# Graph attention layer with two layer norms and a GELU feed-forward

A Trainium2 kernel in raw Bass, and a series of changes to it. Each change is traced through the code, then its result is given.

The kernel normalises and projects all nodes first, then walks the nodes in groups of 512 rows, where the pool loads adjacency chunks, the vector engine clamps them, the tensor engine transposes and accumulates them, and the scalar engine marks score signs. Attention is split into a positive and a negative branch, summed in two PSUM accumulators, and each group's residual, second norm and feed-forward run interleaved with the next group's attention. If `wide` is non-zero, every engine then enters a dense second pass that recomputes attention with a row maximum. All buffers are fixed, some of them used in rings of two or four, and explicit semaphores with counted waits order every engine and every DMA.

## The inputs

The reference program's inputs, by name, type and shape:

~~~text
x: float32 [8192, 256]
adj: int32 [8192, 8192]
L0_gnn_W: float32 [256, 32]
L0_gnn_a: float32 [64, 1]
L0_gnn_fc_w: float32 [256, 32]
L0_gnn_fc_b: float32 [256]
L0_gnn_ln1_g: float32 [256]
L0_gnn_ln1_b: float32 [256]
L0_gnn_ln2_g: float32 [256]
L0_gnn_ln2_b: float32 [256]
L0_gnn_fc1_w: float32 [512, 256]
L0_gnn_fc1_b: float32 [512]
L0_gnn_fc2_w: float32 [256, 512]
L0_gnn_fc2_b: float32 [256]
~~~

## The kernel

This version passes the check below.

~~~python
from contextlib import ExitStack
import concourse.bass as bass
from concourse import mybir
F32 = mybir.dt.float32
BF16 = mybir.dt.bfloat16
ALU = mybir.AluOpType
ACT = mybir.ActivationFunctionType
AX_X = mybir.AxisListType.X
RMAX = bass.bass_isa.ReduceOp.max
P = 128
ALPHA = 0.2
EPS = 1e-5
PARTS = 3
WIDE = -1.0
MASKED = -9e15
STEEP = 2.0 ** 40
def build_gat(nc, x, adj, w, w_t, a_pair, fc_t, fc_b, ln1_gb, ln2_gb, fc1_t, fc1_b, fc2_t, fc2_b, out):
    N, DIM = x.shape
    F = w.shape[1]
    FO = F + 1
    HID = fc1_t.shape[1]
    KC = DIM // P
    HC = HID // P
    JB = N // P
    ROWS = 512
    RB = ROWS // P
    GROUPS = N // ROWS
    UNIT = 4
    UNITS = JB // UNIT
    CHUNKS = UNITS // 2
    CCOLS = N // CHUNKS
    X_RING = 4
    RING = 4
    AHEAD = RING - 1
    W3 = PARTS * FO
    CONSTS = 6
    CONSTS_ALL = CONSTS + PARTS + 2
    NODE_STEPS = 6
    ATT_STEPS = 8
    BAT = 16
    x_v = x.rearrange("(n p) d -> p n d", p=P)
    adj_v = adj.rearrange("(n p) j -> p n j", p=P)
    out_v = out.rearrange("(n p) d -> p n d", p=P)
    with ExitStack() as ctx:
        def sb(name, shape, dt=F32):
            return ctx.enter_context(nc.sbuf_tensor(name, shape, dt))
        def pb(name, shape, dt=F32):
            return ctx.enter_context(nc.psum_tensor(name, shape, dt))
        def sem(name):
            return ctx.enter_context(nc.semaphore(name))
        w_aug = sb("w_aug", [P, KC, F + 2])
        w_tr = sb("w_tr", [F, DIM])
        a_sd = sb("a_sd", [F, 2])
        fc_sb = sb("fc_sb", [F, DIM])
        fcb_row = sb("fcb_row", [P, DIM])
        fc2b_row = sb("fc2b_row", [P, DIM])
        ln1 = sb("ln1", [P, 2, KC])
        ln2 = sb("ln2", [P, 2, KC])
        fc1_sb = sb("fc1_sb", [P, KC, HID])
        fc1b = sb("fc1b", [P, HC])
        fc2_sb = sb("fc2_sb", [P, HC, DIM])
        ident = sb("ident", [P, P])
        identb = sb("identb", [P, P], BF16)
        ones_n = sb("ones_n", [P, P])
        fold3 = sb("fold3", [W3, FO])
        minus_half = sb("minus_half", [P, RB])
        eps = sb("eps", [P, RB])
        scratch = sb("scratch", [P, 1])
        f_dst_range = sb("f_dst_range", [P, 1])
        wide = sb("wide", [P, 1])
        wh = sb("wh", [P, JB, FO])
        sd = sb("sd", [P, 2, JB])
        s_rows = sb("s_rows", [P, N])
        s_now = sb("s_now", [P, ROWS])
        s_turned = sb("s_turned", [JB, P])
        steep_d = sb("steep_d", [P, JB])
        edge = sb("edge", [P, 2])
        edge_all = sb("edge_all", [P, 2])
        d_shift = sb("d_shift", [P, JB])
        s_top = sb("s_top", [P, JB])
        s_guard = sb("s_guard", [P, JB])
        row_args = sb("row_args", [P, 2, JB])
        row_scale = sb("row_scale", [P, 2, JB])
        col_scale = sb("col_scale", [P, 2, JB])
        wh_sum = sb("wh_sum", [P, F])
        mean_row = sb("mean_row", [P, F])
        vals = [sb(f"vals{k}", [P, JB, W3], BF16) for k in range(2)]
        cut = [sb(f"cut{k}", [P, BAT, FO]) for k in range(2)]
        masks = [sb(f"masks{k}", [P, RB, CCOLS], BF16) for k in range(RING)]
        above = [sb(f"above{k}", [P, UNIT, ROWS], BF16) for k in range(2)]
        pos = [sb(f"pos{k}", [P, UNIT, ROWS], BF16) for k in range(2)]
        neg = [sb(f"neg{k}", [P, UNIT, ROWS], BF16) for k in range(2)]
        sums = sb("sums", [W3, 2, ROWS])
        scaled = [sb(f"scaled{k}", [P, RB, FO]) for k in range(2)]
        total = sb("total", [P, RB, FO])
        lonely = sb("lonely", [P, RB])
        lonely_mean = sb("lonely_mean", [P, RB, F])
        denom = sb("denom", [P, RB])
        inv_denom = sb("inv_denom", [P, RB])
        numer = sb("numer", [P, RB, F])
        att = sb("att", [P, RB, F])
        att_t = sb("att_t", [F, ROWS])
        x_in = [sb(f"x_in{k}", [P, RB, DIM]) for k in range(2)]
        x_fcb = x_in[1]
        x_mid = sb("x_mid", [P, RB, DIM])
        x_fc2b = sb("x_fc2b", [P, RB, DIM])
        h_n = sb("h_n", [P, RB, DIM])
        h_t = sb("h_t", [P, KC, ROWS])
        act_t = sb("act_t", [P, HC, ROWS])
        y_out = sb("y_out", [P, RB, DIM])
        stats = [sb(f"stats{k}", [P, RB, 6]) for k in range(2)]
        mean_var = [sb(f"mean_var{k}", [P, RB, 2]) for k in range(2)]
        var_eps = sb("var_eps", [P, RB])
        rstd = [sb(f"rstd{k}", [P, RB]) for k in range(2)]
        flipped = [pb(f"flipped{k}", [P, UNIT, ROWS], BF16) for k in range(2)]
        acc = [pb(f"acc{k}", [P, ROWS]) for k in range(2)]
        tail = [pb(f"tail{k}", [P, ROWS]) for k in range(2)]
        pre_x = [x_in[0], x_in[1], x_mid, x_fc2b]
        pre_h = [h_n[:], y_out[:]]
        pre_t = [h_t[:], act_t[:, 0:KC, :]]
        spare = flipped[0][:].rearrange("p j r -> p (j r)").bitcast(F32)
        pre_tail = [[tail[c][:] for c in range(KC)], [spare[:, c * ROWS:(c + 1) * ROWS] for c in range(KC)]]
        DENSE_COLS = 2 * ROWS
        DENSE_STEPS = N // DENSE_COLS
        HALF = N // 2
        dense_adj = [masks[k][:].rearrange("p r c -> p (r c)") for k in range(2)]
        scores = pos[0][:].rearrange("p j r -> p (j r)").bitcast(F32)
        ceiling = neg[0][:].rearrange("p j r -> p (j r)").bitcast(F32)
        weights_t = above[0][:].rearrange("p j r -> p (j r)").bitcast(F32)
        d_rows = s_rows
        dense_s = sb("dense_s", [P, 1])
        dense_tops = sb("dense_tops", [P, DENSE_STEPS])
        dense_top = sb("dense_top", [P, 1])
        s_dram = nc.dram_tensor("s_dram", [1, N], F32).ap()
        w_landed = sem("w_landed")
        gb_landed = sem("gb_landed")
        tail_w_landed = sem("tail_w_landed")
        x_landed = [sem(f"x_landed{k}") for k in range(X_RING)]
        consts = sem("consts")
        wa_ready = sem("wa_ready")
        wa_saved = sem("wa_saved")
        stat_step = sem("stat_step")
        stats_done = sem("stats_done")
        rstd_step = sem("rstd_step")
        rstd_done = sem("rstd_done")
        normed = sem("normed")
        h_flipped = sem("h_flipped")
        h_t_done = sem("h_t_done")
        projected = sem("projected")
        nodes_saved = sem("nodes_saved")
        s_flipped = sem("s_flipped")
        s_turned_ready = sem("s_turned_ready")
        s_written = sem("s_written")
        s_landed = [sem("s_landed_first"), sem("s_landed_rest")]
        node_step = sem("node_step")
        edges_local = sem("edges_local")
        edges_done = sem("edges_done")
        scales_ready = sem("scales_ready")
        wh_summed = sem("wh_summed")
        mean_ready = sem("mean_ready")
        mean_saved = sem("mean_saved")
        cut_step = sem("cut_step")
        vals_ready = sem("vals_ready")
        adj_landed = [sem(f"adj_landed{k}") for k in range(RING)]
        mask_ready = sem("mask_ready")
        chunk_flipped = sem("chunk_flipped")
        unit_flipped = sem("unit_flipped")
        rows_taken = sem("rows_taken")
        above_ready = sem("above_ready")
        pos_ready = sem("pos_ready")
        neg_ready = sem("neg_ready")
        unit_added = sem("unit_added")
        sums_saved = sem("sums_saved")
        folded = sem("folded")
        att_step = sem("att_step")
        att_flipped = sem("att_flipped")
        att_t_ready = sem("att_t_ready")
        proj_ready = sem("proj_ready")
        x_fcb_ready = sem("x_fcb_ready")
        x_mid_ready = sem("x_mid_ready")
        stats2_step = sem("stats2_step")
        stats2_done = sem("stats2_done")
        rstd2_step = sem("rstd2_step")
        rstd2_done = sem("rstd2_done")
        x_fc2b_ready = sem("x_fc2b_ready")
        normed2 = sem("normed2")
        h2_flipped = sem("h2_flipped")
        h2_t_done = sem("h2_t_done")
        fc1_ready = sem("fc1_ready")
        gelu_done = sem("gelu_done")
        fc2_ready = sem("fc2_ready")
        y_ready = sem("y_ready")
        y_stored = sem("y_stored")
        x2_landed = sem("x2_landed")
        wide_ready = sem("wide_ready")
        d_flipped = sem("d_flipped")
        d_turned_ready = sem("d_turned_ready")
        d_written = sem("d_written")
        d_landed = sem("d_landed")
        dense_landed = sem("dense_landed")
        dense_step = sem("dense_step")
        dense_scores = sem("dense_scores")
        dense_exps = sem("dense_exps")
        dense_flipped = sem("dense_flipped")
        dense_copied = sem("dense_copied")
        dense_added = sem("dense_added")
        def over_groups(eng, body):
            body(0, first=True)
            with eng.Fori(1, GROUPS - 1) as g:
                body(g)
            body(GROUPS - 1, last=True)
        def over_turns(eng, body):
            body(0, first=True)
            with eng.Fori(1, GROUPS // X_RING - 1) as i:
                body(i)
            body(GROUPS // X_RING - 1, last=True)
        def if_wide(eng):
            eng.wait_ge(wide_ready, 1)
            return eng.If(eng.value_load(wide[0:1, 0:1].bitcast(mybir.dt.int32)) != 0)
        block = ctx.enter_context(nc.Block())
        @block.sync
        def _(sp):
            def load_x(to, n):
                return sp.dma_start(to[:], x_v[:, bass.ds(n * RB, RB), :])
            load_x(pre_x[0], 0).then_inc(x_landed[0], 16)
            sp.dma_start(w_aug[:, :, 0:F], w.rearrange("(c p) f -> p c f", p=P)).then_inc(w_landed, 16)
            sp.dma_start(w_tr[:], w_t).then_inc(w_landed, 16)
            sp.dma_start(a_sd[:], a_pair).then_inc(w_landed, 16)
            for k in range(1, X_RING):
                load_x(pre_x[k], k).then_inc(x_landed[k], 16)
            sp.dma_start(ln1[:], ln1_gb).then_inc(gb_landed, 16)
            sp.dma_start(ln2[:], ln2_gb).then_inc(gb_landed, 16)
            sp.dma_start(fc1b[:], fc1_b).then_inc(gb_landed, 16)
            sp.dma_start(fc_sb[:], fc_t).then_inc(tail_w_landed, 16)
            sp.dma_start(fc1_sb[:], fc1_t.rearrange("(c p) h -> p c h", p=P)).then_inc(tail_w_landed, 16)
            sp.dma_start(fc2_sb[:], fc2_t.rearrange("(c p) d -> p c d", p=P)).then_inc(tail_w_landed, 16)
            sp.dma_start(fcb_row[:], fc_b.to_broadcast([P, DIM])).then_inc(tail_w_landed, 16)
            sp.dma_start(fc2b_row[:], fc2_b.to_broadcast([P, DIM])).then_inc(tail_w_landed, 16)
            with sp.Fori(1, GROUPS // X_RING) as i:
                for k in range(X_RING):
                    sp.wait_ge(normed, (i - 1) * X_RING + k + 1)
                    load_x(pre_x[k], i * X_RING + k).then_inc(x_landed[k], 16)
            def store(q, part, at):
                half = RB // 2
                sp.wait_ge(y_ready, q * 2 + part + 1)
                sp.dma_start(out_v[:, bass.ds(at * RB + part * half, half), :],
                             y_out[:, part * half:(part + 1) * half, :]).then_inc(y_stored, 16)
            def finish(q, at, first=False):
                if not first:
                    sp.wait_ge(x_fcb_ready, q)
                    sp.wait_ge(y_stored, q * 2 * 16)
                load_x(x_in[0], at).then_inc(x2_landed, 16)
                store(q, 0, at)
                store(q, 1, at)
            sp.wait_ge(s_turned_ready, 1)
            sp.dma_start(s_dram.rearrange("a (b p) -> (a b) p", p=P), s_turned[:]).then_inc(s_written, 16)
            sp.wait_ge(s_written, 16)
            for k, at in enumerate((slice(0, ROWS), slice(ROWS, N))):
                sp.dma_start(s_rows[:, at], s_dram[:, at].to_broadcast([P, at.stop - at.start]))\
                    .then_inc(s_landed[k], 16)
            finish(0, 0, first=True)
            with sp.Fori(1, GROUPS) as q:
                finish(q, q)
            sp.wait_ge(y_stored, 16 * 2 * GROUPS)
            with if_wide(sp):
                sp.wait_ge(d_turned_ready, 1)
                sp.dma_start(s_dram.rearrange("a (b p) -> (a b) p", p=P), s_turned[:]).then_inc(d_written, 16)
                sp.wait_ge(d_written, 16)
                sp.wait_ge(rows_taken, GROUPS)
                sp.dma_start(d_rows[:], s_dram.to_broadcast([P, N])).then_inc(d_landed, 16)
                with sp.Fori(0, GROUPS) as g:
                    finish(GROUPS + g, g)
                sp.wait_ge(y_stored, 16 * 4 * GROUPS)
        @block.gpsimd
        def _(pool):
            def load_chunk(g, c):
                pool.dma_start(masks[c % RING][:], adj_v[:, bass.ds(g * RB, RB), c * CCOLS:(c + 1) * CCOLS])\
                    .then_inc(adj_landed[c % RING], 16)
            for c in range(AHEAD):
                load_chunk(0, c)
            nc.gpsimd.memset(ident[:], 0.0).then_inc(consts, 1)
            nc.gpsimd.memset(fold3[:], 0.0).then_inc(consts, 1)
            nc.gpsimd.memset(minus_half[:], -0.5).then_inc(consts, 1)
            nc.gpsimd.memset(eps[:], EPS).then_inc(consts, 1)
            nc.gpsimd.memset(wh[:], 1.0).then_inc(consts, 1)
            nc.gpsimd.memset(ones_n[:], 1.0 / N).then_inc(consts, 1)
            pool.wait_ge(consts, CONSTS)
            nc.gpsimd.affine_select(out=ident[:], in_=ident[:], compare_op=ALU.not_equal, fill=1.0,
                                    base=0, pattern=[[-1, P]], channel_multiplier=1).then_inc(consts, 1)
            for part in range(PARTS):
                nc.gpsimd.affine_select(out=fold3[:], in_=fold3[:], compare_op=ALU.not_equal, fill=1.0,
                                        base=-part * FO, pattern=[[-1, FO]], channel_multiplier=1)\
                    .then_inc(consts, 1)
                pool.wait_ge(consts, CONSTS + 2 + part)
            nc.gpsimd.tensor_copy(identb[:], ident[:]).then_inc(consts, 1)
            def inverse_deviation(step, base, mv, to, done):
                nc.gpsimd.tensor_tensor(var_eps[:], mv[:, :, 1], eps[:], ALU.add).then_inc(step, 1)
                pool.wait_ge(step, base + 1)
                nc.gpsimd.tensor_tensor(to[:], var_eps[:], minus_half[:], ALU.pow).then_inc(done, 1)
                pool.wait_ge(done, base + 1)
            with pool.Fori(0, GROUPS // X_RING) as i:
                for k in range(X_RING):
                    t = i * X_RING + k
                    pool.wait_ge(stats_done, t + 1)
                    inverse_deviation(rstd_step, t, mean_var[k % 2], rstd[k % 2], rstd_done)
            pool.wait_ge(edges_local, 2)
            nc.gpsimd.partition_all_reduce(edge_all[:], edge[:], P, RMAX).then_inc(edges_done, 1)
            pool.wait_ge(tail_w_landed, 5 * 16)
            def body(g, first=False, last=False):
                q = g - 1
                for c in range(CHUNKS):
                    if not (last and c + AHEAD >= CHUNKS):
                        if not (first and c == 0):
                            pool.wait_ge(chunk_flipped, g * CHUNKS + c)
                        ahead = c + AHEAD
                        load_chunk(g + ahead // CHUNKS, ahead % CHUNKS)
                    if not first:
                        finish_rows(q, c)
            def finish_rows(q, c):
                if c == 0:
                    pool.wait_ge(x2_landed, 16 * (q + 1))
                    nc.gpsimd.tensor_tensor(x_fcb[:], x_in[0][:],
                                            fcb_row[:].unsqueeze(1).to_broadcast([P, RB, DIM]),
                                            ALU.add).then_inc(x_fcb_ready, 1)
                if c == 2:
                    pool.wait_ge(stats2_done, q + 1)
                    inverse_deviation(rstd2_step, q, mean_var[0], rstd[0], rstd2_done)
                    pool.wait_ge(x_mid_ready, q + 1)
                    nc.gpsimd.tensor_tensor(x_fc2b[:], x_mid[:],
                                            fc2b_row[:].unsqueeze(1).to_broadcast([P, RB, DIM]),
                                            ALU.add).then_inc(x_fc2b_ready, 1)
            over_groups(pool, body)
            for c in range(CHUNKS):
                finish_rows(GROUPS - 1, c)
            with if_wide(pool):
                pool.wait_ge(chunk_flipped, GROUPS * CHUNKS)
                with pool.Fori(0, GROUPS) as g:
                    with pool.Fori(0, RB) as r:
                        n = g * RB + r
                        pool.wait_ge(att_step, GROUPS * ATT_STEPS + n * (ATT_STEPS // RB))
                        for k in range(2):
                            pool.dma_start(dense_adj[k], adj_v[:, n, k * HALF:(k + 1) * HALF])\
                                .then_inc(dense_landed, 16)
                    for c in range(CHUNKS):
                        finish_rows(GROUPS + g, c)
        def affine_flip(to, got, gb, ready):
            for c in range(KC):
                last = nc.scalar.activation(to[:, c, :], got[c], ACT.Identity,
                                            bias=gb[:, 1, c:c + 1], scale=gb[:, 0, c:c + 1])
            last.then_inc(ready, 1)
        @block.scalar
        def _(act):
            act.wait_ge(gb_landed, 3 * 16)
            act.wait_ge(wa_ready, 1)
            for c in range(KC):
                last = nc.scalar.activation(w_aug[:, c, F:F + 2], acc[1][:, 2 * c:2 * c + 2], ACT.Copy)
            last.then_inc(wa_saved, 1)
            def save_nodes(t, k):
                got = acc[k][:, 0:RB * (F + 2)].rearrange("p (r f) -> p r f", r=RB)
                nc.scalar.activation(wh[:, bass.ds(t * RB, RB), 0:F], got[:, :, 0:F], ACT.Copy)
                nc.scalar.activation(sd[:, :, bass.ds(t * RB, RB)],
                                     got[:, :, F:F + 2].rearrange("p r k -> p k r"), ACT.Copy)\
                    .then_inc(nodes_saved, 1)
            act.wait_ge(consts, CONSTS_ALL)
            def turn(i, first=False, last=False):
                for k in range(X_RING):
                    t = i * X_RING + k
                    if not (first and k == 0):
                        act.wait_ge(projected, t)
                    act.wait_ge(h_flipped, t + 1)
                    affine_flip(pre_t[k % 2], pre_tail[k % 2], ln1, h_t_done)
                    if not (first and k == 0):
                        save_nodes(t - 1, (k - 1) % 2)
            over_turns(act, turn)
            act.wait_ge(projected, GROUPS)
            save_nodes(GROUPS - 1, 1)
            act.wait_ge(s_flipped, 1)
            nc.scalar.activation(s_turned[:], tail[1][0:JB, 0:P], ACT.Copy).then_inc(s_turned_ready, 1)
            act.wait_ge(node_step, NODE_STEPS)
            nc.scalar.activation(col_scale[:, 0, :], d_shift[:], ACT.Exp)
            nc.scalar.activation(col_scale[:, 1, :], d_shift[:], ACT.Exp, scale=ALPHA)
            nc.scalar.activation(row_scale[:], row_args[:], ACT.Exp).then_inc(scales_ready, 1)
            nc.scalar.preload_act_table(ACT.Gelu)
            def mark(g, u):
                for j in range(UNIT):
                    jb = u * UNIT + j
                    last = nc.scalar.activation(above[u % 2][:, j, :], s_now[:],
                                                ACT.Relu, bias=steep_d[:, jb:jb + 1])
                last.then_inc(above_ready, 1)
            def finish_rows(q, u):
                if u == 0:
                    act.wait_ge(unit_added, (q + 1) * UNITS)
                    for k in range(2):
                        last = nc.scalar.activation(sums[:, k, :], acc[k][0:W3, :], ACT.Copy)
                    last.then_inc(sums_saved, 1)
                if u == 3:
                    act.wait_ge(att_flipped, q + 1)
                    nc.scalar.activation(att_t[:], tail[1][0:F, :], ACT.Copy).then_inc(att_t_ready, 1)
                if u == 7:
                    act.wait_ge(h2_flipped, q + 1)
                    affine_flip(h_t, [t[:] for t in tail], ln2, h2_t_done)
                if 8 <= u < 8 + HC:
                    m = u - 8
                    act.wait_ge(fc1_ready, q * HC + m + 1)
                    nc.scalar.activation(act_t[:, m, :], tail[m % 2][:], ACT.Gelu,
                                         bias=fc1b[:, m:m + 1]).then_inc(gelu_done, 1)
            def body(g, first=False, last=False):
                for u in range(UNITS):
                    if not (last and u == UNITS - 1):
                        if u == UNITS - 1:
                            act.wait_ge(rows_taken, g + 2)
                        if not (first and u == 0):
                            act.wait_ge(pos_ready, g * UNITS + u)
                        nxt = u + 1
                        mark(g + nxt // UNITS, nxt % UNITS)
                    if not first:
                        finish_rows(g - 1, u)
            act.wait_ge(rows_taken, 1)
            mark(0, 0)
            over_groups(act, body)
            for u in range(UNITS):
                finish_rows(GROUPS - 1, u)
            with if_wide(act):
                act.wait_ge(s_written, 16)
                act.wait_ge(d_flipped, 1)
                nc.scalar.activation(s_turned[:], tail[1][0:JB, 0:P], ACT.Copy).then_inc(d_turned_ready, 1)
                with act.Fori(0, GROUPS) as g:
                    with act.Fori(0, RB) as r:
                        with act.Fori(0, DENSE_STEPS) as c:
                            K = (g * RB + r) * DENSE_STEPS + c
                            act.wait_ge(dense_scores, K + 1)
                            nc.scalar.activation(scores, scores, ACT.Exp, bias=dense_top[:])\
                                .then_inc(dense_exps, 1)
                            act.wait_ge(dense_flipped, K + 1)
                            for k in range(2):
                                last = nc.scalar.activation(weights_t[:, k * ROWS:(k + 1) * ROWS],
                                                            tail[k][:], ACT.Copy)
                            last.then_inc(dense_copied, 1)
                    for u in range(1, UNITS):
                        finish_rows(GROUPS + g, u)
        @block.tensor
        def _(pe):
            pe.wait_ge(w_landed, 3 * 16)
            for c in range(KC):
                last = nc.tensor.matmul(acc[1][:, 2 * c:2 * c + 2], w_tr[:, c * P:(c + 1) * P], a_sd[:],
                                        start=True, stop=True)
            last.then_inc(wa_ready, 1)
            pe.wait_ge(consts, CONSTS_ALL)
            pe.wait_ge(wa_saved, 1)
            def flip_rows(rows, to, done):
                for c in range(KC):
                    for r in range(RB):
                        last = nc.tensor.transpose(to[c][:, r * P:(r + 1) * P],
                                                   rows[:, r, c * P:(c + 1) * P], ident[:])
                last.then_inc(done, 1)
            def flip_group(t, k, free=None):
                pe.wait_ge(normed, t + 1)
                if free is not None:
                    pe.wait_ge(h_t_done, free)
                flip_rows(pre_h[k], pre_tail[k], h_flipped)
            def project(t, k, free=None):
                pe.wait_ge(h_t_done, t + 1)
                if free is not None:
                    pe.wait_ge(nodes_saved, free)
                for r in range(RB):
                    for c in range(KC):
                        last = nc.tensor.matmul(acc[k][:, r * (F + 2):(r + 1) * (F + 2)],
                                                pre_t[k][:, c, r * P:(r + 1) * P], w_aug[:, c, :],
                                                start=(c == 0), stop=(c == KC - 1))
                last.then_inc(projected, 1)
            def turn(i, first=False, last=False):
                for k in range(X_RING):
                    t = i * X_RING + k
                    if not (last and k == X_RING - 1):
                        flip_group(t + 1, (k + 1) % 2, None if first and k == 0 else t)
                    project(t, k % 2, None if first and k < 2 else t - 1)
            flip_group(0, 0)
            over_turns(pe, turn)
            pe.wait_ge(nodes_saved, GROUPS)
            nc.tensor.transpose(tail[1][0:JB, 0:P], sd[:, 0, :], ident[:]).then_inc(s_flipped, 1)
            pe.wait_ge(wh_summed, 1)
            nc.tensor.matmul(tail[0][:, 0:F], ones_n[:], wh_sum[:], start=True, stop=True).then_inc(mean_ready, 1)
            pe.wait_ge(mean_saved, 1)
            def flip(g, u):
                c = u // 2
                if u % 2 == 0:
                    pe.wait_ge(mask_ready, g * CHUNKS + c + 1)
                for j in range(UNIT):
                    col = (u % 2 * UNIT + j) * P
                    for r in range(RB):
                        last = nc.tensor.transpose(flipped[u % 2][:, j, r * P:(r + 1) * P],
                                                   masks[c % RING][:, r, col:col + P], identb[:])
                last.then_inc(unit_flipped, 1)
                if u % 2:
                    pe.wait_ge(unit_flipped, g * UNITS + u + 1)
                    pe.sem_inc(chunk_flipped, 1)
            def add(g, u):
                for k, side, ready in ((0, pos, pos_ready), (1, neg, neg_ready)):
                    pe.wait_ge(ready, g * UNITS + u + 1)
                    for j in range(UNIT):
                        jb = u * UNIT + j
                        last = nc.tensor.matmul(acc[k][0:W3, :], vals[k][:, jb, :], side[u % 2][:, j, :],
                                                start=(jb == 0), stop=(jb == JB - 1))
                last.then_inc(unit_added, 1)
            def finish_rows(q, u):
                if u == 1:
                    pe.wait_ge(sums_saved, q + 1)
                    for r in range(RB):
                        for k in range(2):
                            last = nc.tensor.matmul(tail[0][:, (2 * r + k) * FO:(2 * r + k + 1) * FO],
                                                    sums[:, k, r * P:(r + 1) * P], fold3[:],
                                                    start=True, stop=True)
                    last.then_inc(folded, 1)
                if u == 3:
                    pe.wait_ge(att_step, (q + 1) * ATT_STEPS)
                    for r in range(RB):
                        last = nc.tensor.transpose(tail[1][0:F, r * P:(r + 1) * P], att[:, r, :], ident[:])
                    last.then_inc(att_flipped, 1)
                if u == 4:
                    pe.wait_ge(att_t_ready, q + 1)
                    for r in range(RB):
                        last = nc.tensor.matmul(tail[r // 2][:, r % 2 * DIM:(r % 2 + 1) * DIM],
                                                att_t[:, r * P:(r + 1) * P], fc_sb[:], start=True, stop=True)
                    last.then_inc(proj_ready, 1)
                if u == 7:
                    pe.wait_ge(normed2, q + 1)
                    flip_rows(h_n, tail, h2_flipped)
                if 8 <= u < 8 + HC:
                    m = u - 8
                    pe.wait_ge(h2_t_done, q + 1)
                    if m >= 2:
                        pe.wait_ge(gelu_done, q * HC + m - 1)
                    for c in range(KC):
                        last = nc.tensor.matmul(tail[m % 2][:], fc1_sb[:, c, m * P:(m + 1) * P], h_t[:, c, :],
                                                start=(c == 0), stop=(c == KC - 1))
                    last.then_inc(fc1_ready, 1)
                if 12 <= u < 15:
                    pe.wait_ge(gelu_done, (q + 1) * HC)
                    for r in ((0,), (1,), (2, 3))[u - 12]:
                        for m in range(HC):
                            last = nc.tensor.matmul(tail[r // 2][:, r % 2 * DIM:(r % 2 + 1) * DIM],
                                                    act_t[:, m, r * P:(r + 1) * P], fc2_sb[:, m, :],
                                                    start=(m == 0), stop=(m == HC - 1))
                    if u > 12:
                        last.then_inc(fc2_ready, 1)
            def body(g, first=False, last=False):
                for u in range(UNITS):
                    if not (first and u < 2):
                        pe.wait_ge(neg_ready, g * UNITS + u - 1)
                    flip(g, u)
                    if u > 0:
                        if u == 1 and not first:
                            pe.wait_ge(sums_saved, g)
                        if first and (u - 1) % (BAT // UNIT) == 0:
                            pe.wait_ge(vals_ready, (u - 1) // (BAT // UNIT) + 1)
                        add(g, u - 1)
                    elif not first:
                        add(g - 1, UNITS - 1)
                    if not first:
                        finish_rows(g - 1, u)
            over_groups(pe, body)
            add(GROUPS - 1, UNITS - 1)
            pe.wait_ge(tail_w_landed, 5 * 16)
            for u in range(UNITS):
                finish_rows(GROUPS - 1, u)
            with if_wide(pe):
                pe.wait_ge(y_ready, 2 * GROUPS)
                nc.tensor.transpose(tail[1][0:JB, 0:P], sd[:, 1, :], ident[:]).then_inc(d_flipped, 1)
                with pe.Fori(0, GROUPS) as g:
                    with pe.Fori(0, RB) as r:
                        for c in range(DENSE_STEPS):
                            K = (g * RB + r) * DENSE_STEPS + c
                            blocks = DENSE_COLS // P
                            pe.wait_ge(dense_exps, K + 1)
                            for b in range(blocks):
                                last = nc.tensor.transpose(tail[b // RB][:, b % RB * P:(b % RB + 1) * P],
                                                           scores[:, b * P:(b + 1) * P], ident[:])
                            last.then_inc(dense_flipped, 1)
                            pe.wait_ge(dense_copied, K + 1)
                            for b in range(blocks):
                                jb = c * blocks + b
                                last = nc.tensor.matmul(acc[0][:, 0:FO], weights_t[:, b * P:(b + 1) * P],
                                                        wh[:, jb, :], start=(jb == 0), stop=(jb == JB - 1))
                            last.then_inc(dense_added, 1)
                    for u in range(2, UNITS):
                        finish_rows(GROUPS + g, u)
        @block.vector
        def _(dve):
            def row_stats(xt, st, mv, step, base, done):
                for r in range(RB):
                    last = nc.vector.bn_stats(st[:, r, :], xt[:, r, :])
                last.then_inc(step, 1)
                dve.wait_ge(step, base + 1)
                nc.vector.memset(scratch[:], 0.0)
                for r in range(RB):
                    last = nc.vector.bn_aggr(mv[:, r, :], st[:, r, :])
                last.then_inc(done, 1)
            def normalise(xt, to, mv, rs, done):
                for r in range(RB):
                    last = nc.vector.tensor_scalar(to[:, r, :], xt[:, r, :], mv[:, r, 0:1], rs[:, r:r + 1],
                                                   ALU.subtract, ALU.mult)
                last.then_inc(done, 1)
            def stats_of(i, k):
                dve.wait_ge(x_landed[k], i * 16 + 16)
                row_stats(pre_x[k], stats[k % 2], mean_var[k % 2], stat_step, i * X_RING + k, stats_done)
            def turn(i, first=False, last=False):
                for k in range(X_RING):
                    t = i * X_RING + k
                    if not (last and k == X_RING - 1):
                        stats_of(i + (k + 1) // X_RING, (k + 1) % X_RING)
                    dve.wait_ge(rstd_done, t + 1)
                    dve.wait_ge(stats_done, t + 1)
                    if not (first and k < 2):
                        dve.wait_ge(h_flipped, t - 1)
                    normalise(pre_x[k], pre_h[k % 2], mean_var[k % 2], rstd[k % 2], normed)
            dve.wait_ge(consts, CONSTS_ALL)
            stats_of(0, 0)
            over_turns(dve, turn)
            steps = [0]
            def node(ins):
                steps[0] += 1
                ins.then_inc(node_step, 1)
                dve.wait_ge(node_step, steps[0])
            dve.wait_ge(nodes_saved, GROUPS)
            nc.vector.reduce_max(edge[:, 0:1], sd[:, 1, :], AX_X).then_inc(edges_local, 1)
            nc.vector.tensor_reduce(edge[:, 1:2], sd[:, 1, :], AX_X, ALU.min, negate=True)\
                .then_inc(edges_local, 1)
            nc.vector.reduce_sum(wh_sum[:], wh[:, :, 0:F].rearrange("p n f -> p f n"), AX_X).then_inc(wh_summed, 1)
            node(nc.vector.tensor_scalar(steep_d[:], sd[:, 1, :], STEEP, None, ALU.mult))
            dve.wait_ge(edges_done, 1)
            node(nc.vector.tensor_scalar(d_shift[:], sd[:, 1, :], edge_all[:, 0:1], None, ALU.subtract))
            node(nc.vector.tensor_scalar(s_top[:], sd[:, 0, :], edge_all[:, 0:1], None, ALU.add))
            node(nc.vector.scalar_tensor_tensor(out=s_guard[:], in0=s_top[:], scalar=ALPHA, in1=s_top[:],
                                                op0=ALU.mult, op1=ALU.max))
            node(nc.vector.tensor_tensor(row_args[:, 0, :], s_top[:], s_guard[:], ALU.subtract))
            node(nc.vector.scalar_tensor_tensor(out=row_args[:, 1, :], in0=s_top[:], scalar=ALPHA,
                                                in1=s_guard[:], op0=ALU.mult, op1=ALU.subtract))
            assert steps[0] == NODE_STEPS
            dve.wait_ge(mean_ready, 1)
            nc.vector.tensor_copy(mean_row[:], tail[0][:, 0:F]).then_inc(mean_saved, 1)
            dve.wait_ge(scales_ready, 1)
            cuts = [0]
            def part(ins):
                cuts[0] += 1
                ins.then_inc(cut_step, 1)
                dve.wait_ge(cut_step, cuts[0])
            def cut_values(b):
                at = slice(b * BAT, (b + 1) * BAT)
                for k in range(2):
                    hi, mid, lo = (vals[k][:, at, n * FO:(n + 1) * FO] for n in range(PARTS))
                    part(nc.vector.tensor_tensor(cut[0][:], wh[:, at, :],
                                                 col_scale[:, k, at].unsqueeze(2).to_broadcast([P, BAT, FO]),
                                                 ALU.mult))
                    part(nc.vector.tensor_copy(hi, cut[0][:]))
                    part(nc.vector.tensor_tensor(cut[1][:], cut[0][:], hi, ALU.subtract))
                    part(nc.vector.tensor_copy(mid, cut[1][:]))
                    last = nc.vector.tensor_tensor(lo, cut[1][:], mid, ALU.subtract)
                    if k == 0:
                        part(last)
                    else:
                        last.then_inc(vals_ready, 1)
                        dve.wait_ge(vals_ready, b + 1)
            cut_values(0)
            node(nc.vector.tensor_tensor(f_dst_range[:], edge_all[:, 0:1], edge_all[:, 1:2], ALU.add))
            nc.vector.tensor_scalar(wide[:], f_dst_range[:], WIDE, None, ALU.is_gt).then_inc(wide_ready, 1)
            def clean(g, c):
                dve.wait_ge(adj_landed[c % RING], (g * (CHUNKS // RING) + c // RING + 1) * 16)
                m = masks[c % RING]
                nc.vector.tensor_scalar(m[:], m[:], 0.0, 1.0, ALU.max, ALU.min).then_inc(mask_ready, 1)
            def take_rows(g):
                nc.vector.tensor_scalar(s_now[:], s_rows[:, bass.ds(g * ROWS, ROWS)], STEEP, None, ALU.mult)\
                    .then_inc(rows_taken, 1)
            def finish_rows(q, u):
                if u == 2:
                    dve.wait_ge(folded, q + 1)
                    got = tail[0][:, 0:RB * 2 * FO].rearrange("p (r k f) -> p r k f", r=RB, k=2)
                    n = [0]
                    def step(ins):
                        n[0] += 1
                        ins.then_inc(att_step, 1)
                        dve.wait_ge(att_step, q * ATT_STEPS + n[0])
                    for k in range(2):
                        step(nc.vector.tensor_tensor(
                            scaled[k][:], got[:, :, k, :],
                            row_scale[:, k, bass.ds(q * RB, RB)].unsqueeze(2).to_broadcast([P, RB, FO]),
                            ALU.mult))
                    step(nc.vector.tensor_tensor(total[:], scaled[0][:], scaled[1][:], ALU.add))
                    step(nc.vector.tensor_scalar(lonely[:], total[:, :, F], 0.0, None, ALU.is_equal))
                    nc.vector.tensor_tensor(lonely_mean[:], lonely[:].unsqueeze(2).to_broadcast([P, RB, F]),
                                            mean_row[:].unsqueeze(1).to_broadcast([P, RB, F]), ALU.mult)
                    step(nc.vector.tensor_tensor(denom[:], total[:, :, F], lonely[:], ALU.add))
                    step(nc.vector.reciprocal(inv_denom[:], denom[:]))
                    step(nc.vector.tensor_tensor(numer[:], total[:, :, 0:F], lonely_mean[:], ALU.add))
                    step(nc.vector.tensor_tensor(att[:], numer[:],
                                                 inv_denom[:].unsqueeze(2).to_broadcast([P, RB, F]), ALU.mult))
                    assert n[0] == ATT_STEPS
                if u == 5:
                    dve.wait_ge(proj_ready, q + 1)
                    dve.wait_ge(x_fcb_ready, q + 1)
                    for k in range(2):
                        rows = slice(k * RB // 2, (k + 1) * RB // 2)
                        last = nc.vector.tensor_tensor(x_mid[:, rows, :],
                                                       tail[k][:].rearrange("p (r d) -> p r d", d=DIM),
                                                       x_fcb[:, rows, :], ALU.add)
                    last.then_inc(x_mid_ready, 1)
                    dve.wait_ge(x_mid_ready, q + 1)
                    row_stats(x_mid, stats[0], mean_var[0], stats2_step, q, stats2_done)
                if u == 7:
                    dve.wait_ge(rstd2_done, q + 1)
                    dve.wait_ge(stats2_done, q + 1)
                    normalise(x_mid, h_n, mean_var[0], rstd[0], normed2)
                if u in (14, 15):
                    k = u - 14
                    rows = slice(k * RB // 2, (k + 1) * RB // 2)
                    dve.wait_ge(fc2_ready, q * 2 + k + 1)
                    dve.wait_ge(x_fc2b_ready, q + 1)
                    nc.vector.tensor_tensor(y_out[:, rows, :], tail[k][:].rearrange("p (r d) -> p r d", d=DIM),
                                            x_fc2b[:, rows, :], ALU.add).then_inc(y_ready, 1)
            def body(g, first=False, last=False):
                for u in range(UNITS):
                    if u % 2 == 0 and not (last and u == UNITS - 2):
                        c = u // 2 + 1
                        clean(g + c // CHUNKS, c % CHUNKS)
                    if first and u % (BAT // UNIT) == 0 and u + BAT // UNIT < UNITS:
                        cut_values(u * UNIT // BAT + 1)
                    if first and u == UNITS - 1:
                        dve.wait_ge(s_landed[1], 16)
                    if u == UNITS - 1 and not last:
                        dve.wait_ge(above_ready, (g + 1) * UNITS)
                        take_rows(g + 1)
                    if not first:
                        finish_rows(g - 1, u)
                    U = g * UNITS + u
                    dve.wait_ge(unit_flipped, U + 1)
                    dve.wait_ge(above_ready, U + 1)
                    if not (first and u < 2):
                        dve.wait_ge(unit_added, U - 1)
                    nc.vector.tensor_tensor(pos[u % 2][:], above[u % 2][:], flipped[u % 2][:], ALU.min)\
                        .then_inc(pos_ready, 1)
                    dve.wait_ge(pos_ready, U + 1)
                    nc.vector.tensor_tensor(neg[u % 2][:], flipped[u % 2][:], pos[u % 2][:], ALU.subtract)\
                        .then_inc(neg_ready, 1)
            clean(0, 0)
            dve.wait_ge(s_landed[0], 16)
            take_rows(0)
            over_groups(dve, body)
            for u in range(UNITS):
                finish_rows(GROUPS - 1, u)
            def dense_row_block(n, r):
                PER_BLOCK = 1 + DENSE_STEPS * (5 + 3) + 2
                count = [0]
                def step(ins):
                    count[0] += 1
                    ins.then_inc(dense_step, 1)
                    dve.wait_ge(dense_step, n * PER_BLOCK + count[0])
                def masked_scores(c):
                    half, at = divmod(c * DENSE_COLS, HALF)
                    step(nc.vector.tensor_scalar(scores, d_rows[:, c * DENSE_COLS:(c + 1) * DENSE_COLS],
                                                 dense_s[:], None, ALU.add))
                    step(nc.vector.scalar_tensor_tensor(out=scores, in0=scores, scalar=ALPHA, in1=scores,
                                                        op0=ALU.mult, op1=ALU.max))
                    step(nc.vector.tensor_scalar(ceiling, dense_adj[half][:, at:at + DENSE_COLS],
                                                 -2.0 * MASKED, MASKED, ALU.mult, ALU.add))
                    return nc.vector.tensor_tensor(scores, scores, ceiling, ALU.min)
                dve.wait_ge(dense_landed, (n + 1) * 32)
                nc.vector.tensor_copy(dense_s[:], sd[:, 0, bass.ds(n, 1)])
                for k in range(2):
                    last = nc.vector.tensor_scalar(dense_adj[k], dense_adj[k], 0.0, 1.0, ALU.max, ALU.min)
                step(last)
                for c in range(DENSE_STEPS):
                    step(masked_scores(c))
                    step(nc.vector.reduce_max(dense_tops[:, c:c + 1], scores, AX_X))
                step(nc.vector.tensor_reduce(dense_top[:], dense_tops[:], AX_X, ALU.max, negate=True))
                for c in range(DENSE_STEPS):
                    if c > 0:
                        dve.wait_ge(dense_flipped, n * DENSE_STEPS + c)
                    masked_scores(c).then_inc(dense_scores, 1)
                    dve.wait_ge(dense_scores, n * DENSE_STEPS + c + 1)
                dve.wait_ge(dense_added, (n + 1) * DENSE_STEPS)
                step(nc.vector.reciprocal(inv_denom[:, 0:1], acc[0][:, F:FO]))
                nc.vector.tensor_scalar(att[:, bass.ds(r, 1), :].rearrange("p r f -> p (r f)"),
                                        acc[0][:, 0:F], inv_denom[:, 0:1], None, ALU.mult)\
                    .then_inc(att_step, ATT_STEPS // RB)
                assert count[0] == PER_BLOCK
                dve.wait_ge(att_step, GROUPS * ATT_STEPS + (n + 1) * (ATT_STEPS // RB))
            with if_wide(dve):
                dve.wait_ge(d_landed, 16)
                with dve.Fori(0, GROUPS) as g:
                    with dve.Fori(0, RB) as r:
                        dense_row_block(g * RB + r, r)
                    for u in range(3, UNITS):
                        finish_rows(GROUPS + g, u)
def kernel(x, adj, L0_gnn_W, L0_gnn_a, L0_gnn_fc_w, L0_gnn_fc_b, L0_gnn_ln1_g, L0_gnn_ln1_b,
           L0_gnn_ln2_g, L0_gnn_ln2_b, L0_gnn_fc1_w, L0_gnn_fc1_b, L0_gnn_fc2_w, L0_gnn_fc2_b):
    import numpy as np
    import concourse.bacc as bacc
    from concourse.bass_utils import run_bass_kernel_spmd
    def columns(v):
        return np.asarray(v).reshape(-1, P).T
    laid = {
        "x": np.asarray(x),
        "adj": np.asarray(adj),
        "w": np.asarray(L0_gnn_W),
        "w_t": np.asarray(L0_gnn_W).T,
        "a_pair": np.asarray(L0_gnn_a).reshape(2, -1).T,
        "fc_t": np.asarray(L0_gnn_fc_w).T,
        "fc_b": np.asarray(L0_gnn_fc_b)[None, :],
        "ln1_gb": np.stack([columns(L0_gnn_ln1_g), columns(L0_gnn_ln1_b)], axis=1),
        "ln2_gb": np.stack([columns(L0_gnn_ln2_g), columns(L0_gnn_ln2_b)], axis=1),
        "fc1_t": np.asarray(L0_gnn_fc1_w).T,
        "fc1_b": columns(L0_gnn_fc1_b),
        "fc2_t": np.asarray(L0_gnn_fc2_w).T,
        "fc2_b": np.asarray(L0_gnn_fc2_b)[None, :],
    }
    nc = bacc.Bacc("TRN2", target_bir_lowering=False, num_devices=1)
    arrays, args = {}, []
    for name, v in laid.items():
        arrays[f"in_{name}"] = np.ascontiguousarray(v)
        args.append(nc.dram_tensor(f"in_{name}", v.shape, mybir.dt.from_np(v.dtype), kind="ExternalInput").ap())
    out = nc.dram_tensor("out", laid["x"].shape, F32, kind="ExternalOutput").ap()
    build_gat(nc, *args, out)
    r = run_bass_kernel_spmd(nc, [arrays], core_ids=[0])
    return r.results[0]["out"]
~~~

## The check

Each version is built for the chip and then run in the instruction-level simulator with its race detector on. The run must end, and the outputs must be finite and agree with the reference within bounds. A version can fail by a data race (a PSUM bank conflict among them), a semaphore race, a deadlock, NaN or inf, wrong values, a read of memory that it has not written, or a refusal by the build. The simulator fills memory that was never written with NaN and refuses most reads of bytes that still belong to an earlier tile.

## Change 1, to the kernel above

~~~diff
--- before.py
+++ after.py
@@ -197,6 +197,7 @@
         d_turned_ready = sem("d_turned_ready")
         d_written = sem("d_written")
         d_landed = sem("d_landed")
+        dense_free = sem("dense_free")
         dense_landed = sem("dense_landed")
         dense_step = sem("dense_step")
         dense_scores = sem("dense_scores")
@@ -337,7 +338,7 @@
                 with pool.Fori(0, GROUPS) as g:
                     with pool.Fori(0, RB) as r:
                         n = g * RB + r
-                        pool.wait_ge(att_step, GROUPS * ATT_STEPS + n * (ATT_STEPS // RB))
+                        pool.wait_ge(dense_free, n + 1)
                         for k in range(2):
                             pool.dma_start(dense_adj[k], adj_v[:, n, k * HALF:(k + 1) * HALF])\
                                 .then_inc(dense_landed, 16)
@@ -747,12 +748,13 @@
             for u in range(UNITS):
                 finish_rows(GROUPS - 1, u)
             def dense_row_block(n, r):
-                PER_BLOCK = 1 + DENSE_STEPS * (5 + 3) + 2
+                PER_BLOCK = 1 + DENSE_STEPS * (4 + 3) + 3
                 count = [0]
                 def step(ins):
                     count[0] += 1
                     ins.then_inc(dense_step, 1)
                     dve.wait_ge(dense_step, n * PER_BLOCK + count[0])
+                    nc.vector.memset(scratch[:], 0.0)
                 def masked_scores(c):
                     half, at = divmod(c * DENSE_COLS, HALF)
                     step(nc.vector.tensor_scalar(scores, d_rows[:, c * DENSE_COLS:(c + 1) * DENSE_COLS],
@@ -763,27 +765,34 @@
                                                  -2.0 * MASKED, MASKED, ALU.mult, ALU.add))
                     return nc.vector.tensor_tensor(scores, scores, ceiling, ALU.min)
                 dve.wait_ge(dense_landed, (n + 1) * 32)
+                nc.vector.memset(scratch[:], 0.0)
                 nc.vector.tensor_copy(dense_s[:], sd[:, 0, bass.ds(n, 1)])
                 for k in range(2):
                     last = nc.vector.tensor_scalar(dense_adj[k], dense_adj[k], 0.0, 1.0, ALU.max, ALU.min)
                 step(last)
                 for c in range(DENSE_STEPS):
                     step(masked_scores(c))
-                    step(nc.vector.reduce_max(dense_tops[:, c:c + 1], scores, AX_X))
+                    last = nc.vector.reduce_max(dense_tops[:, c:c + 1], scores, AX_X)
+                step(last)
                 step(nc.vector.tensor_reduce(dense_top[:], dense_tops[:], AX_X, ALU.max, negate=True))
                 for c in range(DENSE_STEPS):
                     if c > 0:
                         dve.wait_ge(dense_flipped, n * DENSE_STEPS + c)
+                        nc.vector.memset(scratch[:], 0.0)
                     masked_scores(c).then_inc(dense_scores, 1)
                     dve.wait_ge(dense_scores, n * DENSE_STEPS + c + 1)
+                    nc.vector.memset(scratch[:], 0.0)
                 dve.wait_ge(dense_added, (n + 1) * DENSE_STEPS)
+                nc.vector.memset(scratch[:], 0.0)
                 step(nc.vector.reciprocal(inv_denom[:, 0:1], acc[0][:, F:FO]))
                 nc.vector.tensor_scalar(att[:, bass.ds(r, 1), :].rearrange("p r f -> p (r f)"),
                                         acc[0][:, 0:F], inv_denom[:, 0:1], None, ALU.mult)\
                     .then_inc(att_step, ATT_STEPS // RB)
                 assert count[0] == PER_BLOCK
                 dve.wait_ge(att_step, GROUPS * ATT_STEPS + (n + 1) * (ATT_STEPS // RB))
+                nc.vector.memset(scratch[:], 0.0).then_inc(dense_free, 1)
             with if_wide(dve):
+                nc.vector.memset(scratch[:], 0.0).then_inc(dense_free, 1)
                 dve.wait_ge(d_landed, 16)
                 with dve.Fori(0, GROUPS) as g:
                     with dve.Fori(0, RB) as r:
~~~

The change adds a `dense_free` semaphore that paces the pool's `dense_adj` loads, inserts `scratch` memsets after vector waits in the dense path, and gives only the last `reduce_max` a step. Two things are to be checked: whether each `dense_adj` reload starts only after every access of the previous row block, and whether the steps counted match `PER_BLOCK` and order every `dense_tops` write before its read.

`pool.wait_ge(dense_free, n + 1)` guards block n's two loads. One count comes from the memset that opens `with if_wide(dve)`, the rest from the memset closing each block behind its `att_step` wait. That wait covers every vector access of `dense_adj` in the block, so each reload follows the last access.

A block counts 1 step for the clamp, 4 per chunk, then 1 and 1, then 3 per chunk, then 1: 7 * `DENSE_STEPS` + 4, which is `PER_BLOCK`. `step(last)` waits for the final `reduce_max`, so `dense_tops` is complete when read.

`scores`, a view of `pos[0]`, is a third matter. At c = 0 the last wait counts `step(masked_scores(c))`. `reduce_max` then reads `scores` uncounted, and the `tensor_scalar` opening `masked_scores(1)` overwrites it. The Trainium skill, "VectorE: DVE Perf Modes", says the flush between vector operations is no data-visibility fence. With `WIDE = -1.0` the branch is always taken, so the overwrite races with the read. The second loop also leaves two successive `scratch` memsets uncounted, but it runs later.

Verdict: it fails with a data race.

Result: the version failed with a data race.

~~~text
RaceCondition: Single-core race (core 0)
WRITE(pos0) without proper synchronization with prior op READ(pos0) which is DVE instruction #1347, but this WRITE is only synchronized with DVE instructions through #1345.
Prior Instruction I-4188 : DVE TensorReduce out=[dt.float32@dense_tops_set:[[8, 128], [1, 1]]] in=[dt.float32@pos0_set:[[1024, 128], [1, 1024]]] op=AluOpType.max axis=AxisListType.X 
Current Instruction I-4189 : DVE TensorScalarPtr out=[dt.float32@pos0_set:[[1024, 128], [1, 1024]]] in=[dt.float32@s_rows_set+1024:[[8192, 128], [1, 1024]], dt.float32@dense_s_set:[[1, 128], [1, 1]]] op0=AluOpType.add reverse0=False op1=AluOpType.bypass reverse1=False apply_transpose=False is_tensor_scalar_addr=False is_scalar_tensor_tensor=False is_tensor_tensor_scan=False negate_second_output=False  update:S[dense_step]++1
~~~

## Change 2, to the kernel above

~~~diff
--- before.py
+++ after.py
@@ -11,7 +11,8 @@
 ALPHA = 0.2
 EPS = 1e-5
 PARTS = 3
-WIDE = -1.0
+WIDE = 60.0
+TINY = 1e-30
 MASKED = -9e15
 STEEP = 2.0 ** 40
 def build_gat(nc, x, adj, w, w_t, a_pair, fc_t, fc_b, ln1_gb, ln2_gb, fc1_t, fc1_b, fc2_t, fc2_b, out):
@@ -223,14 +224,14 @@
             def load_x(to, n):
                 return sp.dma_start(to[:], x_v[:, bass.ds(n * RB, RB), :])
             load_x(pre_x[0], 0).then_inc(x_landed[0], 16)
-            sp.dma_start(w_aug[:, :, 0:F], w.rearrange("(c p) f -> p c f", p=P)).then_inc(w_landed, 16)
             sp.dma_start(w_tr[:], w_t).then_inc(w_landed, 16)
             sp.dma_start(a_sd[:], a_pair).then_inc(w_landed, 16)
+            sp.dma_start(ln1[:], ln1_gb).then_inc(gb_landed, 16)
+            sp.dma_start(w_aug[:, :, 0:F], w.rearrange("(c p) f -> p c f", p=P)).then_inc(w_landed, 16)
             for k in range(1, X_RING):
                 load_x(pre_x[k], k).then_inc(x_landed[k], 16)
-            sp.dma_start(ln1[:], ln1_gb).then_inc(gb_landed, 16)
-            sp.dma_start(ln2[:], ln2_gb).then_inc(gb_landed, 16)
-            sp.dma_start(fc1b[:], fc1_b).then_inc(gb_landed, 16)
+            sp.dma_start(ln2[:], ln2_gb).then_inc(tail_w_landed, 16)
+            sp.dma_start(fc1b[:], fc1_b).then_inc(tail_w_landed, 16)
             sp.dma_start(fc_sb[:], fc_t).then_inc(tail_w_landed, 16)
             sp.dma_start(fc1_sb[:], fc1_t.rearrange("(c p) h -> p c h", p=P)).then_inc(tail_w_landed, 16)
             sp.dma_start(fc2_sb[:], fc2_t.rearrange("(c p) d -> p c d", p=P)).then_inc(tail_w_landed, 16)
@@ -276,13 +277,11 @@
             def load_chunk(g, c):
                 pool.dma_start(masks[c % RING][:], adj_v[:, bass.ds(g * RB, RB), c * CCOLS:(c + 1) * CCOLS])\
                     .then_inc(adj_landed[c % RING], 16)
-            for c in range(AHEAD):
-                load_chunk(0, c)
             nc.gpsimd.memset(ident[:], 0.0).then_inc(consts, 1)
             nc.gpsimd.memset(fold3[:], 0.0).then_inc(consts, 1)
             nc.gpsimd.memset(minus_half[:], -0.5).then_inc(consts, 1)
             nc.gpsimd.memset(eps[:], EPS).then_inc(consts, 1)
-            nc.gpsimd.memset(wh[:], 1.0).then_inc(consts, 1)
+            nc.gpsimd.memset(wh[:, :, F:FO], 1.0).then_inc(consts, 1)
             nc.gpsimd.memset(ones_n[:], 1.0 / N).then_inc(consts, 1)
             pool.wait_ge(consts, CONSTS)
             nc.gpsimd.affine_select(out=ident[:], in_=ident[:], compare_op=ALU.not_equal, fill=1.0,
@@ -293,6 +292,8 @@
                     .then_inc(consts, 1)
                 pool.wait_ge(consts, CONSTS + 2 + part)
             nc.gpsimd.tensor_copy(identb[:], ident[:]).then_inc(consts, 1)
+            for c in range(AHEAD):
+                load_chunk(0, c)
             def inverse_deviation(step, base, mv, to, done):
                 nc.gpsimd.tensor_tensor(var_eps[:], mv[:, :, 1], eps[:], ALU.add).then_inc(step, 1)
                 pool.wait_ge(step, base + 1)
@@ -305,7 +306,7 @@
                     inverse_deviation(rstd_step, t, mean_var[k % 2], rstd[k % 2], rstd_done)
             pool.wait_ge(edges_local, 2)
             nc.gpsimd.partition_all_reduce(edge_all[:], edge[:], P, RMAX).then_inc(edges_done, 1)
-            pool.wait_ge(tail_w_landed, 5 * 16)
+            pool.wait_ge(tail_w_landed, 7 * 16)
             def body(g, first=False, last=False):
                 q = g - 1
                 for c in range(CHUNKS):
@@ -350,7 +351,6 @@
             last.then_inc(ready, 1)
         @block.scalar
         def _(act):
-            act.wait_ge(gb_landed, 3 * 16)
             act.wait_ge(wa_ready, 1)
             for c in range(KC):
                 last = nc.scalar.activation(w_aug[:, c, F:F + 2], acc[1][:, 2 * c:2 * c + 2], ACT.Copy)
@@ -362,6 +362,7 @@
                                      got[:, :, F:F + 2].rearrange("p r k -> p k r"), ACT.Copy)\
                     .then_inc(nodes_saved, 1)
             act.wait_ge(consts, CONSTS_ALL)
+            act.wait_ge(gb_landed, 16)
             def turn(i, first=False, last=False):
                 for k in range(X_RING):
                     t = i * X_RING + k
@@ -415,6 +416,7 @@
                         mark(g + nxt // UNITS, nxt % UNITS)
                     if not first:
                         finish_rows(g - 1, u)
+            act.wait_ge(tail_w_landed, 7 * 16)
             act.wait_ge(rows_taken, 1)
             mark(0, 0)
             over_groups(act, body)
@@ -613,7 +615,6 @@
                     if not (first and k < 2):
                         dve.wait_ge(h_flipped, t - 1)
                     normalise(pre_x[k], pre_h[k % 2], mean_var[k % 2], rstd[k % 2], normed)
-            dve.wait_ge(consts, CONSTS_ALL)
             stats_of(0, 0)
             over_turns(dve, turn)
             steps = [0]
@@ -688,7 +689,8 @@
                     step(nc.vector.tensor_scalar(lonely[:], total[:, :, F], 0.0, None, ALU.is_equal))
                     nc.vector.tensor_tensor(lonely_mean[:], lonely[:].unsqueeze(2).to_broadcast([P, RB, F]),
                                             mean_row[:].unsqueeze(1).to_broadcast([P, RB, F]), ALU.mult)
-                    step(nc.vector.tensor_tensor(denom[:], total[:, :, F], lonely[:], ALU.add))
+                    step(nc.vector.scalar_tensor_tensor(out=denom[:], in0=total[:, :, F], scalar=TINY,
+                                                        in1=lonely[:], op0=ALU.max, op1=ALU.add))
                     step(nc.vector.reciprocal(inv_denom[:], denom[:]))
                     step(nc.vector.tensor_tensor(numer[:], total[:, :, 0:F], lonely_mean[:], ALU.add))
                     step(nc.vector.tensor_tensor(att[:], numer[:],
~~~

The change raises `WIDE`, floors `denom` with `TINY`, reorders startup loads, moves `ln2` and `fc1b` onto `tail_w_landed`, narrows the `wh` memset, and moves or drops several waits. Two things are to be checked: whether every reader of `ln1`, `ln2`, `fc1b` and the tail weights is ordered after their loads, and whether every element of `wh` is written before it is read.

`gb_landed` is raised only by the `ln1` load, 16 in all, and the scalar engine waits for 16 before its first `turn`. Seven loads raise `tail_w_landed` to 7 * 16 = 112, issued without a wait between them. The pool waits for 112 before it reads `fcb_row` or `fc2b_row`. The scalar engine waits for 112 before `mark(0, 0)`, ahead of any use of `ln2` or `fc1b`. `above_ready` and then `pos_ready` carry that order to the tensor engine's `add(0, 0)`, and `fc_sb`, `fc1_sb` and `fc2_sb` are read only from group 1 on. Its own `5 * 16` wait comes later and finds 112.

`FO = F + 1`, so the memset fills column F of all `JB` blocks. `save_nodes` writes columns 0 to F - 1, `RB` blocks for each of `GROUPS` values of t, which makes `JB`. The scalar engine waits for `CONSTS_ALL`, 11, before the first of them. The vector engine's wait for `nodes_saved` at `GROUPS` therefore orders both writers before `wh_sum` and `cut_values`; it reads no other constant, so its dropped `consts` wait guarded nothing more. Where `WIDE` at 60 skips the dense pass, `d_shift` is no lower than -60, so an edge weighs at least about e^-60, roughly 9e-27, far above `TINY`, and a row whose `total` is 0 still gets a `denom` of 1.

Verdict: it passes the check.

Result: the version passed the check.

## Change 3, on top of change 2

This one passes the check and is taken as given; a later change starts from it.

~~~diff
--- before.py
+++ after.py
@@ -562,7 +562,7 @@
                         finish_rows(g - 1, u)
             over_groups(pe, body)
             add(GROUPS - 1, UNITS - 1)
-            pe.wait_ge(tail_w_landed, 5 * 16)
+            pe.wait_ge(tail_w_landed, 7 * 16)
             for u in range(UNITS):
                 finish_rows(GROUPS - 1, u)
             with if_wide(pe):
@@ -755,6 +755,7 @@
                     count[0] += 1
                     ins.then_inc(dense_step, 1)
                     dve.wait_ge(dense_step, n * PER_BLOCK + count[0])
+                    nc.vector.memset(scratch[:], 0.0)
                 def masked_scores(c):
                     half, at = divmod(c * DENSE_COLS, HALF)
                     step(nc.vector.tensor_scalar(scores, d_rows[:, c * DENSE_COLS:(c + 1) * DENSE_COLS],
@@ -765,6 +766,7 @@
                                                  -2.0 * MASKED, MASKED, ALU.mult, ALU.add))
                     return nc.vector.tensor_tensor(scores, scores, ceiling, ALU.min)
                 dve.wait_ge(dense_landed, (n + 1) * 32)
+                nc.vector.memset(scratch[:], 0.0)
                 nc.vector.tensor_copy(dense_s[:], sd[:, 0, bass.ds(n, 1)])
                 for k in range(2):
                     last = nc.vector.tensor_scalar(dense_adj[k], dense_adj[k], 0.0, 1.0, ALU.max, ALU.min)
~~~

## Change 4, on top of change 3

~~~diff
--- before.py
+++ after.py
@@ -306,7 +306,7 @@
                     inverse_deviation(rstd_step, t, mean_var[k % 2], rstd[k % 2], rstd_done)
             pool.wait_ge(edges_local, 2)
             nc.gpsimd.partition_all_reduce(edge_all[:], edge[:], P, RMAX).then_inc(edges_done, 1)
-            pool.wait_ge(tail_w_landed, 7 * 16)
+            pool.wait_ge(tail_w_landed, 5 * 16)
             def body(g, first=False, last=False):
                 q = g - 1
                 for c in range(CHUNKS):
@@ -755,7 +755,6 @@
                     count[0] += 1
                     ins.then_inc(dense_step, 1)
                     dve.wait_ge(dense_step, n * PER_BLOCK + count[0])
-                    nc.vector.memset(scratch[:], 0.0)
                 def masked_scores(c):
                     half, at = divmod(c * DENSE_COLS, HALF)
                     step(nc.vector.tensor_scalar(scores, d_rows[:, c * DENSE_COLS:(c + 1) * DENSE_COLS],
@@ -766,7 +765,6 @@
                                                  -2.0 * MASKED, MASKED, ALU.mult, ALU.add))
                     return nc.vector.tensor_tensor(scores, scores, ceiling, ALU.min)
                 dve.wait_ge(dense_landed, (n + 1) * 32)
-                nc.vector.memset(scratch[:], 0.0)
                 nc.vector.tensor_copy(dense_s[:], sd[:, 0, bass.ds(n, 1)])
                 for k in range(2):
                     last = nc.vector.tensor_scalar(dense_adj[k], dense_adj[k], 0.0, 1.0, ALU.max, ALU.min)
~~~

The change lowers the pool's wait on `tail_w_landed` from `7 * 16` to `5 * 16` and removes the `scratch` memsets from `dense_row_block`. Two things are to be checked: whether the pool's reads of `fcb_row` and `fc2b_row` are ordered after their loads have landed, and whether each dense vector step still sees its predecessor's results through the `dense_step` and `dense_landed` waits alone.

Seven loads raise `tail_w_landed` to 112, so a count of 80 names no particular five. Two lines before it, `pool.wait_ge(edges_local, 2)` needs `nodes_saved` at `GROUPS`, which leads back through `projected`, `h_flipped` and `normed` to the last `x_landed` waits. Those x loads come from sync's `Fori`, issued behind the seven, and their 128 partitions use all 16 DMA engines. The Trainium skill, "DMA: Bandwidth & Descriptors", states that an engine's semaphore increment lands only after every earlier write from that engine. All seven loads and their counts have landed when the pool reaches `5 * 16`, so `fcb_row` and `fc2b_row` are complete.

`(n + 1) * 32` needs both half-row loads of block n, and the pool issues the next pair only after that block's `att_step`. `dense_s` is written ahead of two clamps, and `step(last)` waits for the second. Every later `step` waits for its own instruction, and the second loop's final `tensor_tensor` is awaited on `dense_scores`. The removed memsets wrote only `scratch`, which nothing reads, and raised no count.

Verdict: it passes the check.

Result: the version passed the check.

## Change 5, to the kernel above

~~~diff
--- before.py
+++ after.py
@@ -350,7 +350,6 @@
             last.then_inc(ready, 1)
         @block.scalar
         def _(act):
-            act.wait_ge(gb_landed, 3 * 16)
             act.wait_ge(wa_ready, 1)
             for c in range(KC):
                 last = nc.scalar.activation(w_aug[:, c, F:F + 2], acc[1][:, 2 * c:2 * c + 2], ACT.Copy)
@@ -362,6 +361,7 @@
                                      got[:, :, F:F + 2].rearrange("p r k -> p k r"), ACT.Copy)\
                     .then_inc(nodes_saved, 1)
             act.wait_ge(consts, CONSTS_ALL)
+            act.wait_ge(gb_landed, 16)
             def turn(i, first=False, last=False):
                 for k in range(X_RING):
                     t = i * X_RING + k
~~~

The change removes the scalar engine's opening wait for `3 * 16` on `gb_landed` and adds a wait for `16` on it before the first `turn`. Two things are to be checked: whether `gb_landed` reaching `16` guarantees that `ln1` has fully landed before `affine_flip` reads it, and whether the later scalar reads of `ln2` and `fc1b` are ordered after their loads.

Sync's loads of `ln1`, `ln2` and `fc1b` each raise `gb_landed` by 16, to 48, with no wait between them. Each covers 128 partitions, so each sends single increments from 16 DMA engines. The Trainium skill, "DMA: Bandwidth & Descriptors", states that when two DMAs in flight share a semaphore, the later one's early increments can fill the count. Ten from `ln1` and six from `ln2` make 16 while six engines still owe their part of `ln1`. The scalar engine's earlier waits, `wa_ready` and `consts`, do not depend on these loads, and `h_flipped` at 1 adds only `x_landed[0]` and `x_landed[1]`, whose loads are issued before them. Nothing else holds back `affine_flip`.

`ln2` and `fc1b` are read in `finish_rows`, past the wait for `projected` at `GROUPS`. That needs x loads issued behind the three on all 16 engines, whose increments land after each engine's earlier writes. Those reads are ordered.

The wait for 16 is thus open to increments from more than one load, a semaphore race on `gb_landed`, and on the chip `ln1` can be read before it is complete.

Verdict: it fails with a semaphore race.

Result: the version failed with a semaphore race.

~~~text
SemaphoreRace: Activation (I-480) waits for semaphore $101 gb_landed >= 16, which can be met by SP (I-59) (incremented it to 16) and also by SP (I-61) (incremented it to 48): on hardware the wait may pass after either.
~~~
